# A change to a kernel

A Trainium2 kernel in raw Bass. Each change is traced through the code before it is run; then its result is given, and at the end why.

## The inputs

The reference program's inputs, by name, type and shape:

~~~text
L0_attn_x: float32 [8, 512, 128]
L0_attn_Wq: float32 [4, 128, 128]
L0_attn_bq: float32 [4, 128]
L0_attn_Wk: float32 [4, 128, 128]
L0_attn_bk: float32 [4, 128]
L0_attn_Wv: float32 [4, 128, 128]
L0_attn_bv: float32 [4, 128]
L0_attn_Wo: float32 [4, 128, 128]
L0_attn_bo: float32 [4, 128]
L0_attn_W1: float32 [4, 128, 512]
L0_attn_b1: float32 [4, 512]
L0_attn_W2: float32 [4, 512, 128]
L0_attn_b2: float32 [4, 128]
L0_attn_g1: float32 [4, 128]
L0_attn_be1: float32 [4, 128]
L0_attn_g2: float32 [4, 128]
L0_attn_be2: float32 [4, 128]
L0_attn_gf: float32 [128]
L0_attn_bef: float32 [128]
L0_ffn_router_w: float32 [128, 16]
L0_ffn_router_b: float32 [16]
L0_ffn_w_gate: float32 [16, 128, 176]
L0_ffn_w_up: float32 [16, 128, 176]
L0_ffn_w_down: float32 [16, 176, 128]
L0_ffn_sw_gate: float32 [128, 176]
L0_ffn_sw_up: float32 [128, 176]
L0_ffn_sw_down: float32 [176, 128]
L0_c: float32 [8, 128]
L0_wmod: float32 [128, 768]
~~~

## The kernel

This version passes the check below. Parts that the changes do not touch are left out, as marked.

~~~python
import numpy as np
import concourse.bass as bass
from concourse import mybir
from contextlib import ExitStack
F32 = mybir.dt.float32
BF16 = mybir.dt.bfloat16
U32 = mybir.dt.uint32
ALU = mybir.AluOpType
ACT = mybir.ActivationFunctionType
AXX = mybir.AxisListType.X
ds = bass.ds
P = 128
B, S, D = 8, 512, 128
L, H, HD, FF = 4, 16, 8, 512
NT = S // P
TILES = B * NT
EV = HD + 1
CW = EV * D
CB = CW // 3
SW = EV * H
# ... lines 21 to 23 left out
NB = 3 * D
# ... lines 25 to 33 left out
def wait(engine, sem, value):
    if isinstance(value, int) and value <= 0:
        return
    engine.wait_ge(sem, value)
def wait_apart(engine, sem, value, ready, *more):
    waits = ((sem, value),) + more
    for _, value in waits:
        if not isinstance(value, int):
            engine.compute_val(value)
    engine.wait_ge(ready, 1)
    for sem, value in waits:
        wait(engine, sem, value)
def adaln_block_kernel(nc, x, Wq, bq, Wk, bk, Wv, bv, Wo, bo, W1, b1, W2, b2, g1, be1, g2, be2, gf, bef,
                       router_w, router_b, w_gate, w_up, w_down, sw_gate, sw_up, sw_down, c, wmod, out):
    E = router_w.shape[1]
    F = w_gate.shape[2]
    FA, FB = P, F - P
# ... lines 51 to 54 left out
    CT = CAP // P
# ... lines 56 to 58 left out
    MODS = 6 * D
    x_v = x.rearrange("b (n p) d -> b p n d", p=P)
    out_v = out.rearrange("b (n p) d -> b p n d", p=P)
    mod_dram = nc.dram_tensor("mod_scratch", [B, MODS], F32, kind="Internal").ap()
# ... lines 63 to 66 left out
    with ExitStack() as ctx:
        def sb(name, shape, dt=F32):
            return ctx.enter_context(nc.sbuf_tensor(name, shape, dt))
        def sem(name):
            return ctx.enter_context(nc.semaphore(name))
        ident = sb("ident", [P, P])
# ... lines 73 to 98 left out
        csT = sb("csT", [P, B])
        table_use = sb("table_use", [P, 1])
        wmod_s = sb("wmod_s", [P, MODS])
        mod8 = sb("mod8", [B, MODS])
        gsign = sb("gsign", [B, 2, D])
        mod = sb("mod", [P, B, 6, D])
        x0 = sb("x0", [P, TILES, D])
        X = sb("X", [P, TILES, D])
        xs = sb("xs", [P, NT, D])
# ... lines 108 to 122 left out
        tot = sb("tot", [P, EV, H])
        rden = sb("rden", [P, H])
        att = sb("att", [P, D])
        attT = sb("attT", [P, P])
        y1 = sb("y1", [P, 2, D])
        st1 = sb("st1", [P, 2, 6])
        mv1 = sb("mv1", [P, 2, 2])
        var1 = sb("var1", [P, 2])
        rstd1 = sb("rstd1", [P, 2])
        shift1 = sb("shift1", [P, 2])
        xn1 = sb("xn1", [P, 2, D])
        xg1 = sb("xg1", [P, D])
        hT = sb("hT", [P, FC, S])
        y2 = sb("y2", [P, NT, D])
        st2 = sb("st2", [P, NT, 6])
        mv2 = sb("mv2", [P, NT, 2])
        var2 = sb("var2", [P, NT])
        rstd2 = sb("rstd2", [P, NT])
        less_mean2 = sb("less_mean2", [P, NT])
        shift2 = sb("shift2", [P, NT])
        xn2 = sb("xn2", [P, NT, D])
        xg2 = sb("xg2", [P, NT, D])
        ps = ctx.enter_context(nc.psum_tensor("ps", [P, 8, 512], F32))
        ps_cum = ps[:, 0:3, 0:CB]
        ps_qkv = ps[:, 3, 0:NB]
        ps_s = ps[:, 4, :]
        ps_h = ps[:, 5, :]
        ps_t = ps[:, 6, :]
# ... lines 151 to 157 stand in the diff
        bias_loaded = sem("bias_loaded")
        b1_loaded = sem("b1_loaded")
        qkv_loaded = sem("qkv_loaded")
        bias_split = sem("bias_split")
        mod_stored = sem("mod_stored")
        mod_loaded = sem("mod_loaded")
        consts_ready = sem("consts_ready")
        const_step = sem("const_step")
        setup_step = sem("setup_step")
        c_silu = sem("c_silu")
        mod_ps = sem("mod_ps")
        mod8_ready = sem("mod8_ready")
        bias_ready = sem("bias_ready")
        x_ready = sem("x_ready")
        names = """xs_load w1_load x1s_load
            xt_ps qkv_ps qt_ps cum_ps inter_ps att_t_ps wo_ps h_ps x1t_ps w2_ps
            xt_sb er_ready v_sb qt_sb att_t_sb gelu_done x1t_sb
            qk_ready p_done kvt_done kvm_ready red_done tot_done rden_done att_ready y1_done st1_done mv1_done
            var1_ready norm1_done y2_done st2_done mv2_done var2_ready norm2_done
            kv_ready rstd1_ready shift1_ready less_mean2_ready shift2_ready xg1_done x1_ready rstd2_ready xg2_done""".split()
        (xs_load, w1_load, x1s_load,
         xt_ps, qkv_ps, qt_ps, cum_ps, inter_ps, att_t_ps, wo_ps, h_ps, x1t_ps, w2_ps,
         xt_sb, er_ready, v_sb, qt_sb, att_t_sb, gelu_done, x1t_sb,
         qk_ready, p_done, kvt_done, kvm_ready, red_done, tot_done, rden_done, att_ready, y1_done, st1_done,
         mv1_done, var1_ready, norm1_done, y2_done, st2_done, mv2_done, var2_ready, norm2_done,
         kv_ready, rstd1_ready, shift1_ready, less_mean2_ready, shift2_ready, xg1_done, x1_ready, rstd2_ready, xg2_done) = [sem(n) for n in names]
        out_stored = sem("out_stored")
        def active(i, back):
            return not isinstance(i, int) or 0 <= i // NT - back < STEPS
        def layer_of(i, back):
            return ((i - NT * back) // NT) // B
        def row_of(i, back):
            return ((i - NT * back) // NT) % B
        def tile_of(i, back, n):
            return row_of(i, back) * NT + n
        def first(i):
# ... lines 194 to 208 stand in the diff
                body(i)
            for k in range(STEPS - 1, STEPS + 3):
                body(k * NT)
                for j in DRAIN[k - STEPS + 1]:
                    tail_step(j)
            for j in range(DRAIN[-1][-1] + 1, B + 3):
                tail_step(j)
                if j == ROUTE_AFTER:
                    route(0)
            route(1)
        Hr = x0
        hT_all = kv[:, :, :].rearrange("p n c -> p (n c)")[:, 0:TILES * D]
        f_st, g_st = (sb(f"{n}_st", [P, NT, 6]) for n in "fg")
        f_mean_var, g_mean_var = (sb(f"{n}_mean_var", [P, NT, 2]) for n in "fg")
        f_small, g_small = (sb(f"{n}_small", [P, 4, NT]) for n in "fg")
        z_st = sb("z_st", [P, NT, 6])
        z_mean_var = sb("z_mean_var", [P, NT, 2])
        z_small = sb("z_small", [P, 4, NT])
        z_xn = room[:, 0:S].rearrange("p (n d) -> p n d", n=NT)
        f_xn = ex[:, :, :].rearrange("p a c -> p (a c)").rearrange("p (n d) -> p n d", n=NT)
        g_xn = xT
        bef_ga = room[:, S:S + B * D].rearrange("p (b d) -> p b d", b=B)
        rw = sb("rw", [P, E])
        swg = sb("swg", [P, 3 * P])
        swd = sb("swd", [P, 2, D])
        sil_a, sil_b, hid_a, hid_b = (hT[:, j, :] for j in range(FC))
        ysh = sb("ysh", [P, NT, D])
        gh = xs
# ... lines 237 to 251 left out
        zrow = room[:, 3 * S:3 * S + CT * D]
# ... lines 253 to 267 left out
        tail_names = """z_stats z_mv z_var z_less_mean z_rstd z_shift z_norm z_scaled f_stats f_mv f_var f_less_mean f_rstd f_shift f_norm f_gain x2_ready gf_ga_ready bef_ga_ready
            x0_shifted g_stats g_mv g_var g_less_mean g_rstd g_shift g_norm g_scaled h_ready gh_done xh_ready
            sw_loaded ht_ps ht_sb lg_ps lg_sb shg_ps sil_done
            hid_done shd_ps ysh_done xsh_done lg_shift lg_exp route_step cnt_ready cnt_ps route_ready xe_zeroed zrow_ready
# ... lines 272 to 274 left out
        q = {n: sem(n) for n in tail_names}
# ... lines 276 to 284 left out
        def modulation(i, m):
            return mod[:, ds(i // NT, 1), m, :].to_broadcast([P, NT, D])
# ... lines 287 to 290 left out
        def rows(engine, body, step=NT, end=TILES):
            body(0)
            with engine.Fori(step, end, step) as i:
                body(i)
        def experts(engine, body):
            body(0, 0)
            with engine.Fori(1, E - 1, 2) as r:
                e = even(r - 1) + 1
                body(e, 1)
                body(e + 1, 0)
            body(E - 1, 1)
        def sp_tail(sp):
# ... lines 303 to 311 left out
            def expert_weights(e, par):
                wait(sp, q["ua_ps"], B + 2 * e - 2 if not isinstance(e, int) or e > 1 else 0)
# ... lines 314 to 349 left out
        def wide(a):
            return a.to_broadcast([P, NT, D])
        def dve_statistics(dve, b, name, source, st):
            wait(dve, q[name + "_mv"], b * NT)
            for n in range(NT):
                dve.bn_stats(st[:, n, :], source[:, b * NT + n, :]).then_inc(q[name + "_stats"], 1)
        def dve_moments(dve, b, name, st, mean_var):
            dve.wait_ge(q[name + "_stats"], (b + 1) * NT)
            wait(dve, q[name + "_norm"], b)
            for n in range(NT):
                dve.bn_aggr(mean_var[:, n, :], st[:, n, :]).then_inc(q[name + "_mv"], 1)
        def pool_root_and_shift(pool, b, name, mean_var, small):
            pool.wait_ge(q[name + "_mv"], (b + 1) * NT)
            wait(pool, q[name + "_norm"], b)
            pool.tensor_scalar(small[:, 0, :], mean_var[:, :, 1], LN_EPS, None, ALU.add).then_inc(q[name + "_var"], 1)
            pool.tensor_scalar(small[:, 1, :], mean_var[:, :, 0], -1.0, None, ALU.mult).then_inc(q[name + "_less_mean"], 1)
            pool.wait_ge(q[name + "_var"], b + 1)
            pool.tensor_tensor(small[:, 2, :], small[:, 0, :], halfneg[:, 0:NT], ALU.pow).then_inc(q[name + "_rstd"], 1)
            pool.wait_ge(q[name + "_rstd"], b + 1)
            pool.wait_ge(q[name + "_less_mean"], b + 1)
            pool.tensor_tensor(small[:, 3, :], small[:, 1, :], small[:, 2, :], ALU.mult).then_inc(q[name + "_shift"], 1)
        def act_normalise(act, b, name, source, small, xn, used):
            act.wait_ge(q[name + "_shift"], b + 1)
            wait(act, q[used], b)
            for n in range(NT):
                ins = act.activation(xn[:, n, :], source[:, b * NT + n, :], ACT.Identity, bias=small[:, 3, n:n + 1],
                                     scale=small[:, 2, n:n + 1])
            ins.then_inc(q[name + "_norm"], 1)
        def dve_head_step(dve, j):
# ... lines 379 to 385 stand in the diff
                dve_statistics(dve, j, "z", x0, z_st)
            if j > 0:
                dve.wait_ge(q["z_scaled"], j)
                dve.tensor_tensor(X[:, tile_rows(j - 1), :], X[:, tile_rows(j - 1), :], wide(mod[:, j - 1:j, 0, :]), ALU.add
                                  ).then_inc(x_ready, NT)
            if j < B:
                dve_moments(dve, j, "z", z_st, z_mean_var)
        def pool_head_step(pool, j):
            if j < B:
                pool_root_and_shift(pool, j, "z", z_mean_var, z_small)
        def act_head_step(act, j):
            if j < B:
                act_normalise(act, j, "z", x0, z_small, z_xn, "z_scaled")
        def dve_tail_step(dve, j):
            if 0 <= j - 1 < B:
                b = j - 1
                dve.wait_ge(q["f_norm"], b + 1)
                dve.wait_ge(q["gf_ga_ready"], 1)
                dve.tensor_tensor(X[:, tile_rows(b), :], f_xn[:, :, :], wide(mod[:, b:b + 1, 2, :]), ALU.mult).then_inc(q["f_gain"], 1)
            if j < B:
                dve.wait_ge(x_ready, LAST - TILES + (j + 1) * NT)
                dve_statistics(dve, j, "f", X, f_st)
            if 0 <= j - 1 < B:
                b = j - 1
                dve.wait_ge(q["x0_shifted"], b + 1)
                dve.wait_ge(q["f_gain"], b + 1)
                dve.tensor_tensor(X[:, tile_rows(b), :], X[:, tile_rows(b), :], x0[:, tile_rows(b), :], ALU.add).then_inc(q["x2_ready"], 1)
            if j < B:
                dve_moments(dve, j, "f", f_st, f_mean_var)
            if 0 <= j - 2 < B:
                b = j - 2
                dve.wait_ge(q["g_norm"], b + 1)
                dve.tensor_tensor(Hr[:, tile_rows(b), :], g_xn[:, :, :], wide(mod[:, b:b + 1, 4, :]), ALU.mult).then_inc(q["g_scaled"], 1)
            if 0 <= j - 1 < B:
                b = j - 1
                dve.wait_ge(q["x2_ready"], b + 1)
                dve_statistics(dve, b, "g", X, g_st)
            if 0 <= j - 2 < B:
                b = j - 2
                dve.wait_ge(q["g_scaled"], b + 1)
                dve.tensor_tensor(Hr[:, tile_rows(b), :], Hr[:, tile_rows(b), :], wide(mod[:, b:b + 1, 3, :]), ALU.add).then_inc(q["h_ready"], 1)
            if 0 <= j - 1 < B:
                dve_moments(dve, j - 1, "g", g_st, g_mean_var)
        def pool_tail_step(pool, j):
            if j < B:
                pool_root_and_shift(pool, j, "f", f_mean_var, f_small)
            if 0 <= j - 1 < B:
                pool_root_and_shift(pool, j - 1, "g", g_mean_var, g_small)
# ... lines 434 to 441 stand in the diff
                pool.wait_ge(q["bef_ga_ready"], 1)
                pool.tensor_tensor(mod[:, :, 2, :], mod[:, :, 2, :], gfb[:, 0:1, :].to_broadcast([P, B, D]), ALU.mult
                                   ).then_inc(q["gf_ga_ready"], 1)
            if k >= 2:
                if (k, s) == (2, 0):
                    pool.wait_ge(q["bef_ga_ready"], 1)
                b = NT * (k - 2) + s
                pool.wait_ge(q["z_norm"], b + 1)
                pool.tensor_tensor(x0[:, tile_rows(b), :], x0[:, tile_rows(b), :], wide(bef_ga[:, b:b + 1, :]), ALU.add).then_inc(q["x0_shifted"], 1)
        def act_tail_step(act, j):
            if j == 0:
                act.wait_ge(qk_ready, TILES * L)
                act.wait_ge(qkv_ps, TILES * L)
            if j < B:
                act_normalise(act, j, "f", X, f_small, f_xn, "f_gain")
            if 0 <= j - 1 < B:
                act_normalise(act, j - 1, "g", X, g_small, g_xn, "g_scaled")
            b = j - 3
            if 0 <= b < B:
                act.wait_ge(q["ht_ps"], b + 1)
                act.activation(hT_all[:, b * S:(b + 1) * S], ps[:, 3, :], ACT.Copy).then_inc(q["ht_sb"], 1)
                act.wait_ge(q["lg_ps"], b + 1)
                act.activation(lg[:, tile_rows(b), :].rearrange("p t e -> p (t e)"), ps[:, 0, 0:NT * E], ACT.Copy).then_inc(q["lg_sb"], 1)
        def pe_tail_step(pe, j):
            b = j - 3
            if not 0 <= b < B:
                return
            if b == 0:
# ... lines 470 to 474 left out
            for n in range(NT):
                mm = pe.transpose(ps[:, 3, n * P:(n + 1) * P], Hr[:, b * NT + n, :], ident[:, :])
            mm.then_inc(q["ht_ps"], 1)
            pe.wait_ge(q["ht_sb"], b + 1)
            wait(pe, q["lg_sb"], b)
            for n in range(NT):
                o = ps[:, 0, n * E:(n + 1) * E]
                pe.matmul(o, ones3[:, :], rb3, start=True, stop=False)
                mm = pe.matmul(o, hT_all[:, (b * NT + n) * P:(b * NT + n + 1) * P], rw[:, :], start=False, stop=True)
            mm.then_inc(q["lg_ps"], 1)
        route_steps = [0]
        def dve_route(dve, half):
# ... lines 487 to 492 left out
            def over_experts(a):
                return a.unsqueeze(2).to_broadcast([P, TH, E])
            def over_tiles(a):
                return a[:, :].unsqueeze(1).to_broadcast([P, TH, E])
            def twice(a):
                return a.unsqueeze(1).to_broadcast([P, 2, TH, E])
# ... lines 499 to 519 left out
            then(dve.tensor_tensor(tmp2[:, :, part], prob[:, :, part], rsum[:, part].unsqueeze(1).to_broadcast([P, 2, TH]), ALU.mult))
# ... lines 521 to 535 left out
        def act_route(act, half):
            part = slice(half * TH, (half + 1) * TH)
            act.wait_ge(q["lg_shift"], half + 1)
            act.activation(pr[:, part, :], ra[:, part, :], ACT.Exp).then_inc(q["lg_exp"], 1)
        def pe_route(pe, half):
# ... lines 541 to 549 left out
            for t in range(last_tile - 1):
                later = max(t + 1, first_tile)
                mm = pe.matmul(ps[:, 6, later * E:last_tile * E].rearrange("p (t e) -> p t e", e=E), ones_bf[:, :],
                               selb[:, t:t + 1, :].to_broadcast([P, last_tile - later, E]), start=False, stop=(t == last_tile - 2))
            mm.then_inc(q["cnt_ps"], 1)
        def pool_tail(pool):
            pool.wait_ge(q["xe_zeroed"], 16 * E)
            def indices(source, b, par, count):
                pool.tensor_copy(idx_s[:, par, :].rearrange("p (t k) -> p t k", k=2),
                                 source[:, ds(b * NT, NT), :]).then_inc(q["idx_ready"], 1)
# ... lines 560 to 578 left out
            def add_h(i):
# ... lines 580 to 582 left out
                pool.tensor_tensor(rows_of(X, i), rows_of(X, i), gh[:, :, :], ALU.add).then_inc(q["xh_ready"], 1)
# ... lines 584 to 600 left out
        def pe_tail(pe):
# ... lines 602 to 610 left out
            def shared_down(i):
# ... lines 612 to 614 left out
                for n in range(NT):
                    o = ps[:, 5, n * P:(n + 1) * P]
                    pe.matmul(o, hid_a[:, n * P:(n + 1) * P], swd[:, 0, :], start=True, stop=False)
                    mm = pe.matmul(o, hid_b[0:FB, n * P:(n + 1) * P], swd[0:FB, 1, :], start=False, stop=True)
                mm.then_inc(q["shd_ps"], 4)
# ... lines 620 to 627 left out
            def transposes(e, par):
                pe.wait_ge(xe_load[par], ((e - par) // 2 + 1) * 16)
                wait(pe, q["xet_sb"], e)
                for j in range(CT):
                    mm = pe.transpose(tile_bank[:, j // 4, (j % 4) * P:(j % 4 + 1) * P], xes[:, par, j * P:(j + 1) * P], ident[:, :])
                mm.then_inc(q["xet_ps"], 1)
# ... lines 634 to 638 left out
            def down(e, par):
# ... lines 640 to 643 left out
                for j in range(CT):
                    o = down_bank[:, j // 4, (j % 4) * P:(j % 4 + 1) * P]
                    pe.matmul(o, ehid_a[:, par, j * P:(j + 1) * P], ewd[:, par, 0, :], start=True, stop=False)
                    mm = pe.matmul(o, ehid_b[0:FB, par, j * P:(j + 1) * P], ewd[0:FB, par, 1, :], start=False, stop=True)
                mm.then_inc(q["ye_ps"], 1)
            pe.wait_ge(q["ysh_done"], TILES)
            transposes(0, 0)
            def expert(e, par):
                hidden(e, par, 0)
                if not isinstance(e, int) or e > 0:
                    down(e - 1, 1 - par)
                if not isinstance(e, int) or e < E - 1:
# ... lines 656 to 659 left out
        def act_tail(act):
# ... lines 661 to 685 left out
            def expert(e, par):
                gates(e, 0)
                if not isinstance(e, int) or e < E - 1:
                    turned(e + 1, 1 - par)
                gates(e, 1)
                if not isinstance(e, int) or e > 0:
# ... lines 692 to 694 left out
        def dve_tail(dve):
# ... lines 696 to 703 left out
            def shared_out(i):
# ... lines 705 to 709 left out
                dve.tensor_tensor(rows_of(X, i), rows_of(X, i), ysh[:, :, :], ALU.add).then_inc(q["xsh_done"], 4)
# ... lines 711 to 723 left out
            def expert(e, par):
                for half in range(2):
                    if half == 1 and (not isinstance(e, int) or e > 0):
# ... lines 727 to 739 left out
            def rows_15(r):
                b = even(r)
                for par in range(2):
                    base = (b + par) * NT
                    dve.wait_ge(gat[par], b * 64 + 128)
                    wait(dve, q["mixg_done"], b + par)
                    for n in range(NT):
                        dve.tensor_scalar(ymix[:, n, :], yg[:, par, 2 * n, :], wgt[:, 0, ds(base + n, 1)], None, ALU.mult
                                          ).then_inc(q["mix1_done"], 1)
                    for n in range(NT):
                        dve.wait_ge(q["mix1_done"], b * 4 + par * 4 + n + 1)
                        dve.scalar_tensor_tensor(out=ymix[:, n, :], in0=yg[:, par, 2 * n + 1, :], scalar=wgt[:, 1, ds(base + n, 1)],
                                                 in1=ymix[:, n, :], op0=ALU.mult, op1=ALU.add).then_inc(q["mix2_done"], 1)
                    dve.wait_ge(q["mix2_done"], b * 4 + par * 4 + 4)
                    wait(dve, out_store[par], b * 8)
                    dve.tensor_tensor(yout[:, par, :, :], ymix[:, :, :], mod[:, ds(b + par, 1), 5, :].to_broadcast([P, NT, D]), ALU.mult
                                      ).then_inc(q["mixg_done"], 1)
                    dve.wait_ge(q["mixg_done"], b + par + 1)
                    dve.tensor_tensor(yout[:, par, :, :], yout[:, par, :, :], X[:, ds(base, NT), :], ALU.add).then_inc(out_ready[par], 1)
            rows(dve, rows_15, 2, B)
        block = ctx.enter_context(nc.Block())
        @block.sync
        def _(sp):
            sp.dma_start(cT[:, :], c.rearrange("b d -> d b"), allow_slow_non_contiguous=True).then_inc(c_loaded, 16)
            sp.dma_start(wmod_s[:, :], wmod).then_inc(c_loaded, 16)
            sp.dma_start(x0[:, 0:NT, :], x_v[0]).then_inc(row0_loaded, 16)
            for n, w in enumerate((Wq, Wk, Wv)):
                sp.dma_start(wqkv[:, :, n * D:(n + 1) * D], w.rearrange("l k n -> k l n")).then_inc(qkv_loaded, 16)
            for b in range(1, B):
                sp.dma_start(x0[:, b * NT:(b + 1) * NT, :], x_v[b]).then_inc(x_loaded, 16)
# ... lines 770 to 785 stand in the diff
                                     g.rearrange("(a l) d -> a (l d)", a=1).to_broadcast([P, L * D])).then_inc(par_loaded, 16)
                    for n, g in enumerate((gf, bef)):
                        sp.dma_start(gfb[:, n, :], g.rearrange("(a d) -> a d", a=1).to_broadcast([P, D])).then_inc(par_loaded, 16)
                if k == 0:
                    sp.dma_start(w1[:, :, :], W1.rearrange("l k n -> k l n")).then_inc(w12_loaded, 16)
                    sp.dma_start(w2[:, :, :, :].rearrange("p l c n -> p (l c) n"),
                                 W2.rearrange("l (c p) n -> p (l c) n", p=P)).then_inc(w12_loaded, 16)
                    sp.dma_start(rw[:, :], router_w).then_inc(q["sw_loaded"], 16)
                    sp.dma_start(swg[:, 0:F], sw_gate).then_inc(q["sw_loaded"], 16)
                    sp.dma_start(swg[:, 2 * P:], sw_up[:, 0:FA]).then_inc(q["sw_loaded"], 16)
                    sp.dma_start(swg[:, P + HB:P + HB + FB], sw_up[:, FA:F]).then_inc(q["sw_loaded"], 16)
                    sp.dma_start(swd[:, 0, :], sw_down[0:FA, :]).then_inc(q["sw_loaded"], 16)
                    sp.dma_start(swd[0:FB, 1, :], sw_down[FA:F, :]).then_inc(q["sw_loaded"], 16)
                if k >= 0:
                    sp.wait_ge(q["zrow_ready"], 1)
# ... lines 801 to 807 stand in the diff
                    sp.dma_start(xs[:, :, :], X[:, ds(row, NT), :]).then_inc(xs_load, 16)
                if isinstance(i, int) and i < NT * NT:
                    first_loads(i // NT)
                if active(i, 2):
                    wait_apart(sp, x1_ready, i - 4, mod_stored)
                    wait(sp, x1t_ps, i - 8)
                    row = tile_of(i, 2, 0)
                    sp.dma_start(x1s[:, :, :], X[:, ds(row, NT), :]).then_inc(x1s_load, 16)
                    wait(sp, h_ps, i - 8)
                    if isinstance(i, int) and i == 2 * NT:
                        sp.wait_ge(w12_loaded, 16 * 2)
                    sp.dma_start(w1s[:, :], w1[:, ds(layer_of(i, 2), 1), :].rearrange("p a f -> p (a f)")
                                 ).then_inc(w1_load, 16)
            steps(sp, step, lambda j: None, lambda j: None, lambda half: None)
            sp_tail(sp)
        @block.gpsimd
        def _(pool):
            done = [0]
            def then(ins):
                done[0] += 1
                ins.then_inc(const_step, 1)
                pool.wait_ge(const_step, done[0])
            then(pool.memset(ident[:, :], 0.0))
            pool.affine_select(out=ident[:, :], in_=ident[:, :], compare_op=ALU.not_equal, fill=1.0, base=0,
                               pattern=[[-1, P]], channel_multiplier=1).then_inc(consts_ready, 1)
            then(pool.memset(tri[:, :], 1.0))
            pool.affine_select(out=tri[:, :], in_=tri[:, :], compare_op=ALU.is_ge, fill=0.0, base=0,
                               pattern=[[1, P]], channel_multiplier=-1).then_inc(consts_ready, 1)
            then(pool.memset(tri_before[:, :], 1.0))
# ... lines 837 to 863 left out
            def outer(i, n):
# ... lines 865 to 867 left out
                pool.tensor_tensor(
                    kv[:, n, :].rearrange("p (e h d) -> p e h d", e=EV, h=H),
                    qk[:, n, 1, :].rearrange("p (h d) -> p h d", h=H).unsqueeze(1).to_broadcast([P, EV, H, HD]),
                    v1[:, n, :, :].unsqueeze(3).to_broadcast([P, EV, H, HD]),
                    ALU.mult).then_inc(kv_ready, 1)
            def step(i):
                if isinstance(i, int) and i == NT:
                    pool.wait_ge(par_loaded, 16 * 7)
                for s in range(4):
# ... lines 877 to 898 left out
                    if active(i, 1):
# ... lines 900 to 904 left out
                        pool.tensor_tensor(X[:, ds(tile_of(i, 1, s), 1), :].rearrange("p a d -> p (a d)"), xg1[:, :],
                                           gains[:, 1, ds(layer, 1), :].rearrange("p a d -> p (a d)"), ALU.add).then_inc(x1_ready, 1)
                    if s == 3 and active(i, 3):
                        layer = layer_of(i, 3)
                        wait_apart(pool, norm2_done, i - 8, consts_ready)
                        pool.tensor_tensor(xg2[:, :, :], xn2[:, :, :],
                                           gains[:, 2, ds(layer, 1), :].to_broadcast([P, NT, D]), ALU.mult
                                           ).then_inc(xg2_done, 4)
                        wait_apart(pool, xg2_done, i - 8, consts_ready)
                        pool.tensor_tensor(X[:, ds(tile_of(i, 3, 0), NT), :], xg2[:, :, :],
                                           gains[:, 3, ds(layer, 1), :].to_broadcast([P, NT, D]), ALU.add
                                           ).then_inc(x_ready, 4)
                    if head_row(i, s):
                        pool_head_step(pool, head_row(i, s))
                    if isinstance(i, int) and 0 <= i < 4 * NT:
# ... lines 920 to 923 left out
        def _(pe):
            pe.wait_ge(c_silu, 1)
            pe.wait_ge(c_loaded, 32)
            for n in range(2):
                mm = pe.matmul(ps[0:B, n, 0:NB], csT[:, :], wmod_s[:, n * NB:(n + 1) * NB], start=True, stop=True)
            mm.then_inc(mod_ps, 1)
            pe.wait_ge(consts_ready, 16)
            def qkv(i, n):
                if isinstance(i, int) and i == 0 and n == 0:
# ... lines 933 to 941 left out
            def attend(T, n, t_bank_free):
                wait(pe, qk_ready, T + 1)
                wait(pe, *t_bank_free)
                pe.transpose(ps_t[:, 0:P], qk[:, n, 0, :], ident[:, :]).then_inc(qt_ps, 1)
                wait(pe, kv_ready, T + 1)
                wait(pe, p_done, T)
                for j in range(3):
                    mm = pe.matmul(ps_cum[:, j, :], tri[:, :], kv[:, n, j * CB:(j + 1) * CB], start=True, stop=True)
                mm.then_inc(cum_ps, 1)
                wait(pe, qt_sb, T + 1)
                wait(pe, tot_done, T)
                mm = pe.matmul(ps_s[:, 0:SW], ones3[:, :], eps3[:, :], start=True, stop=(n == 0))
                if n > 0:
                    wait(pe, kvm_ready, T)
                    mm = pe.matmul(ps_s[:, 0:SW], qT[:, :], kvm[:, :], start=False, stop=True)
                if n < NT - 1:
                    wait(pe, v_sb, T + 1)
                    mm = pe.matmul(ps_s[:, SW:2 * SW], qk[:, n, 1, :], v1[:, n, :, :].rearrange("p e h -> p (e h)"), start=True, stop=True)
                mm.then_inc(inter_ps, 1)
            def att_transpose(u):
                wait(pe, att_ready, u + 1)
                wait(pe, qt_sb, u + 2)
                pe.transpose(ps_t[:, 0:P], att[:, :], ident[:, :]).then_inc(att_t_ps, 1)
            def project(i, u, back):
                if isinstance(u, int) and u == 0:
# ... lines 967 to 973 left out
            def ffn_out(i, s, u):
                if isinstance(i, int) and i == 3 * NT and s == 0:
                    pe.wait_ge(w12_loaded, 16 * 2)
                layer = layer_of(i, 3)
                wait_apart(pe, gelu_done, i - 8, consts_ready, (y1_done, min(u, TILES * L) if isinstance(u, int) else u),
                           (y2_done, i - 12 + 2 * s))
                for m in range(2):
# ... lines 981 to 983 left out
                    for j in range(FC):
                        mm = pe.matmul(o, hT[:, j, n * P:(n + 1) * P], w2[:, ds(layer, 1), j, :].rearrange("p a c -> p (a c)"),
                                       start=False, stop=(j == FC - 1))
                    mm.then_inc(w2_ps, 1)
# ... lines 988 to 993 left out
            def step(i):
                for s in range(2):
                    T = i - 2 + s
                    u = T - 1
                    if s == 1 and active(i, 2):
                        wait(pe, x1s_load, (i - 4) * 4)
                        wait(pe, att_t_sb, (T - 1) if active(i, 1) else TILES * L)
                        for n in range(NT):
                            mm = pe.transpose(ps_t[:, n * P:(n + 1) * P], x1s[:, n, :], ident[:, :])
                        mm.then_inc(x1t_ps, 4)
                    if active(i, 0):
                        qkv(i, 2 * s)
                    if active(i, 1):
                        attend(T, 2 + s, (att_t_sb, T - 1) if s == 0 or not active(i, 2) else (x1t_sb, i - 4))
                    if active(i, 0):
                        qkv(i, 2 * s + 1)
                    if active(i, 1):
                        att_transpose(u)
                    if active(i, 3):
                        ffn_out(i, s, u)
                    if active(i, 1):
                        project(i, u, 1)
                for s in range(2):
                    T = i + s
                    u = T - 1
                    if active(i, 2):
                        ffn_in(i, 2 * s)
                    if active(i, 0):
                        t_free = (xt_sb, i + 8) if s == 1 and active(i, -1) else (att_t_sb, T - 1)
                        attend(T, s, t_free)
                    if active(i, s == 0):
                        att_last = not active(i, 0)
                        if att_last:
                            wait(pe, att_ready, u + 1)
                            wait(pe, x1t_sb, i - 4)
                            wait(pe, att_t_sb, u)
                            pe.transpose(ps_t[:, 0:P], att[:, :], ident[:, :]).then_inc(att_t_ps, 1)
                        else:
                            att_transpose(u)
                    if active(i, 2):
                        ffn_in(i, 2 * s + 1)
# ... lines 1035 to 1047 stand in the diff
        @block.scalar
        def _(act):
            act.wait_ge(c_loaded, 32)
            act.activation(csT[:, :], cT[:, :], ACT.Silu).then_inc(c_silu, 1)
            act.dma_start(bias_f[0:1, 0:E], router_b.rearrange("(a d) -> a d", a=1)).then_inc(bias_loaded, 16)
            rows_each = L * D // 32
            for n, v in enumerate((bq, bk, bv, bo, b2)):
                act.dma_start(bias_f[1 + n * rows_each:1 + (n + 1) * rows_each, :], v.rearrange("l (a d) -> (l a) d", d=32)
# ... lines 1056 to 1061 stand in the diff
                wait(act, qk_ready, i + n - 1)
                act.activation(ex[:, n % 2, :], ps_qkv[:, 0:2 * D], ACT.Exp)
                act.activation(rl[:, n % 2, :], ps_qkv[:, 0:2 * D], ACT.Relu).then_inc(er_ready, 1)
                wait(act, kv_ready, i + n - 3)
                wait(act, inter_ps, i + n - 3)
                act.activation(v1[:, n, 0:HD, :].rearrange("p e h -> p h e"),
                               ps_qkv[:, 2 * D:3 * D].rearrange("p (h e) -> p h e", h=H), ACT.Copy).then_inc(v_sb, 1)
            def q_out(T):
                wait(act, qt_ps, T + 1)
                wait(act, inter_ps, T)
                act.activation(qT[:, :], ps_t[:, 0:P], ACT.Copy).then_inc(qt_sb, 1)
            def att_out(u):
                wait(act, att_t_ps, u + 1)
                wait(act, wo_ps, u)
                act.activation(attT[:, :], ps_t[:, 0:P], ACT.Copy).then_inc(att_t_sb, 1)
            def fetch_table(function):
                act.activation(table_use[:, :], csT[:, 0:1], function)
            def gelu(i, j):
                wait(act, h_ps, i - 8 + j + 1)
                if j == 0:
                    wait(act, w2_ps, i - 8)
                    if isinstance(i, int) and i == 2 * NT:
                        act.wait_ge(b1_loaded, 16)
                layer = layer_of(i, 2)
                act.activation(hT[:, j, :], ps_h, ACT.Gelu, bias=b1c[:, ds(layer, 1), j]).then_inc(gelu_done, 1)
            def norm1(w, par):
                wait(act, shift1_ready, w + 1)
                wait(act, xg1_done, w - 1)
                act.activation(xn1[:, par, :], y1[:, par, :], ACT.Identity, bias=shift1[:, par:par + 1],
                               scale=rstd1[:, par:par + 1]).then_inc(norm1_done, 1)
            def norm2(i):
                wait(act, xg2_done, i - 12)
                wait(act, shift2_ready, i - 8)
                for n in range(NT):
                    act.activation(xn2[:, n, :], y2[:, n, :], ACT.Identity, bias=shift2[:, n:n + 1],
                                   scale=rstd2[:, n:n + 1]).then_inc(norm2_done, 1)
            def step(i):
                for s in range(2):
                    T = i - 2 + s
                    if s == 1 and active(i, 2):
                        wait(act, x1t_ps, i - 4)
                        wait(act, h_ps, i - 8)
                        act.activation(x1T[:, :], ps_t[:, :], ACT.Copy).then_inc(x1t_sb, 4)
                    if active(i, 1):
                        q_out(T)
                    if active(i, 0):
                        qkv_out(i, 2 * s)
                        qkv_out(i, 2 * s + 1)
# ... lines 1110 to 1117 stand in the diff
                    T = i + s
                    if active(i, 0):
                        q_out(T)
                    if active(i, 2):
                        gelu(i, 2 * s)
                    if s == 1 and active(i, 3):
                        norm2(i)
                    if active(i, s == 0):
                        att_out(T - 1)
                    if active(i, 1) and s == 1:
                        norm1(i + s - 2, s % 2)
                    if active(i, 2):
                        gelu(i, 2 * s + 1)
                    if s == 1 and active(i, 0) and active(i, 2):
                        fetch_table(ACT.Exp)
                    if s == 0 and active(i, -1):
                        wait(act, xt_ps, i + 8)
                        wait(act, qkv_ps, i + 4)
                        act.activation(xT[:, :, :].rearrange("p n t -> p (n t)"), ps_t[:, :], ACT.Copy).then_inc(xt_sb, 4)
                    if active(i, 1) and s == 0:
                        norm1(i + s - 2, s % 2)
                    if s == 0 and head_row(i, 1):
                        act_head_step(act, head_row(i, 1))
            steps(act, step, lambda j: act_head_step(act, j), lambda j: act_tail_step(act, j), lambda half: act_route(act, half))
            act_tail(act)
        @block.vector
        def _(dve):
            done = [0]
            def then(ins):
                done[0] += 1
                ins.then_inc(setup_step, 1)
                dve.wait_ge(setup_step, done[0])
            dve_head_step(dve, 0)
            dve.wait_ge(mod_ps, 1)
            for n in range(2):
                last = dve.tensor_copy(mod8[:, n * NB:(n + 1) * NB], ps[0:B, n, 0:NB])
                then(last)
            m3 = mod8[:, :].rearrange("b (g m d) -> b g m d", g=2, m=3)
            then(dve.tensor_scalar(m3[:, :, 1, :], m3[:, :, 1, :], 1.0, None, ALU.add))
            then(dve.tensor_scalar(gsign[:, :, :], m3[:, :, 2, :], 0.0, 2.0, ALU.is_ge, ALU.mult))
            then(dve.tensor_scalar(gsign[:, :, :], gsign[:, :, :], -1.0, None, ALU.add))
# ... lines 1159 to 1165 stand in the diff
                dve.tensor_copy(bias_parts[:, r, :], bias_f[:, :]).then_inc(bias_split, 1)
# ... lines 1167 to 1172 stand in the diff
                wait(dve, kv_ready, i + n - 3)
                dve.scalar_tensor_tensor(out=qk[:, n, :, :].rearrange("p a d -> p (a d)"), in0=ex[:, n % 2, :], scalar=1.0, in1=rl[:, n % 2, :],
                                         op0=ALU.min, op1=ALU.add).then_inc(qk_ready, 1)
            def weigh(T, n):
                wait(dve, cum_ps, T + 1)
                dve.tensor_tensor(prod[:, :].rearrange("p (b e c) -> p b e c", b=3, e=3),
                                  ps_cum.rearrange("p b (e c) -> p b e c", e=3),
                                  qk[:, n, 0, :].unsqueeze(1).unsqueeze(1).to_broadcast([P, 3, 3, D]),
                                  ALU.mult).then_inc(p_done, 1)
            def outputs(T, n):
                wait(dve, inter_ps, T + 1)
                if n == 0:
                    dve.tensor_tensor(kvm[:, :], ps_s[:, SW:2 * SW], headmask[:, :, :].rearrange("p e h -> p (e h)"), ALU.mult).then_inc(kvm_ready, 1)
                elif n < NT - 1:
                    dve.tensor_tensor(kvt[:, :], ps_s[:, SW:2 * SW], headmask[:, :, :].rearrange("p e h -> p (e h)"), ALU.mult).then_inc(kvt_done, 2)
                wait(dve, p_done, T + 1)
                dve.tensor_reduce(red[:, :], prod[:, :].rearrange("p (c d) -> p c d", d=HD), AXX, ALU.add).then_inc(red_done, 1)
                if 0 < n < NT - 1:
                    wait(dve, kvt_done, T + 1 if n == 1 else T + 2)
                    dve.tensor_tensor(kvm[:, :], kvm[:, :], kvt[:, :], ALU.add).then_inc(kvm_ready, n)
                wait(dve, red_done, T + 1)
                dve.tensor_tensor(tot[:, :, :].rearrange("p e h -> p (e h)"), red[:, :], ps_s[:, 0:SW], ALU.add).then_inc(tot_done, 1)
                wait(dve, tot_done, T + 1)
                dve.reciprocal(rden[:, :], tot[:, HD, :]).then_inc(rden_done, 1)
                wait(dve, rden_done, T + 1)
                wait(dve, att_t_ps, T)
                dve.tensor_tensor(att[:, :].rearrange("p (h e) -> p h e", h=H),
                                  tot[:, 0:HD, :].rearrange("p e h -> p h e"),
                                  rden[:, :].unsqueeze(2).to_broadcast([P, H, HD]), ALU.mult).then_inc(att_ready, 1)
            def ffn_residual(i, s, u):
                wait(dve, norm2_done, i - 12)
                for m in range(2):
# ... lines 1205 to 1207 left out
                    dve.tensor_tensor(y2[:, n, :], ps_y[:, m * D:(m + 1) * D],
                                      X[:, ds(tile_of(i, 3, n), 1), :].rearrange("p a d -> p (a d)"), ALU.add).then_inc(y2_done, 1)
# ... lines 1210 to 1219 left out
            def att_residual(i, u, back, n, par):
                wait(dve, wo_ps, u + 1)
                wait(dve, norm1_done, u - 1)
                dve.tensor_tensor(y1[:, par, :], ps_y[:, 2 * D:3 * D],
                                  X[:, ds(tile_of(i, back, n), 1), :].rearrange("p a d -> p (a d)"), ALU.add).then_inc(y1_done, 1)
# ... lines 1225 to 1230 left out
            def step(i):
                for s in range(4):
# ... lines 1233 to 1256 left out
                    if head_row(i, s):
                        dve_head_step(dve, head_row(i, s))
# ... lines 1259 to 1280 left out
~~~

## The check

Each version is built for the chip and then run in the instruction-level simulator with its race detector on. The run must end, and the outputs must be finite and agree with the reference within bounds. A version can fail by a data race, a semaphore race, a deadlock, NaN or inf, wrong values, a read of memory that it has not written, or a refusal by the build. The simulator fills memory that was never written with NaN and refuses most reads of bytes that still belong to an earlier tile. The race detector takes semaphore waits and drains, with what follows from them, as order. Queue order serves between TensorE's matmuls and transposes, except in the row-tile case below; on another engine it does not order a compute instruction's write after an earlier compute instruction's read, whatever the distance. It also counts as data races, when nothing orders them, two engines on one PSUM bank and 32-partition quadrant, reads included; two matmuls from different row tiles of one tiling mode into one bank and quadrant; and two Pool instructions in which different Q7 cores both read or both write the same 16 partitions, the cores being counted from each operand's start partition. A wait on an engine's compute instruction covers its earlier compute instructions. Most reads of SBUF or PSUM bytes last written under another tensor's name are refused, padding included.

## Change 1, to the kernel above

~~~diff
--- before.py
+++ after.py
@@ -151,7 +151,7 @@
         ps_y = ps[:, 7, :]
         x_loaded = sem("x_loaded")
         row0_loaded = sem("row0_loaded")
-        mod0_loaded = sem("mod0_loaded")
+        mod01_loaded = sem("mod01_loaded")
         c_loaded = sem("c_loaded")
         par_loaded = sem("par_loaded")
         w12_loaded = sem("w12_loaded")
@@ -194,15 +194,18 @@
             return i // NT * NT
         ROUTE_AFTER = 7
         DRAIN = ((), (0,), (1,), (2,))
+        def is_first(i):
+            return isinstance(i, int) and i == -NT
         def head_row(i, s):
+            if isinstance(i, int) and i == s == 0:
+                return 2
             if isinstance(i, int) and 0 <= i < 3 * NT and s in (1, 3):
                 return 3 + 2 * (i // NT) + (s == 3)
             return None
         def steps(engine, body, head_step, tail_step, route):
             head_step(0)
+            body(-NT)
             head_step(1)
-            body(-NT)
-            head_step(2)
             for k in range(4):
                 body(k * NT)
             with engine.Fori(4 * NT, (STEPS - 1) * NT, NT) as i:
@@ -379,7 +382,7 @@
             if j > 0:
                 b = j - 1
                 dve.wait_ge(q["z_norm"], b + 1)
-                dve.wait_ge(mod_loaded if b else mod0_loaded, 16 * (B - 1) if b else 16)
+                dve.wait_ge(mod01_loaded if b < 2 else mod_loaded, 16)
                 dve.tensor_tensor(X[:, tile_rows(b), :], z_xn[:, :, :], wide(mod[:, b:b + 1, 1, :]), ALU.mult).then_inc(q["z_scaled"], 1)
             if j < B:
                 dve.wait_ge(x_loaded if j else row0_loaded, 16 * (B - 1) if j else 16)
@@ -434,8 +437,8 @@
         def shift_input(pool, k, s):
             if (k, s) == (0, 1):
                 pool.wait_ge(par_loaded, 16 * 7)
-                pool.wait_ge(mod0_loaded, 16)
-                pool.wait_ge(mod_loaded, 16 * (B - 1))
+                pool.wait_ge(mod01_loaded, 16)
+                pool.wait_ge(mod_loaded, 16)
                 pool.tensor_tensor(bef_ga[:, :, :], mod[:, :, 2, :], gfb[:, 1:2, :].to_broadcast([P, B, D]), ALU.mult
                                    ).then_inc(q["bef_ga_ready"], 1)
             if (k, s) == (0, 3):
@@ -770,16 +773,17 @@
             sp.wait_ge(mod8_ready, 1)
             sp.dma_start(mod_dram, mod8[:, :]).then_inc(mod_stored, 16)
             sp.wait_ge(mod_stored, 16)
-            sp.dma_start(mod[:, 0, :, :].rearrange("p m d -> p (m d)"), mod_dram[0:1, :].to_broadcast([P, MODS])
-                         ).then_inc(mod0_loaded, 16)
+            sp.dma_start(mod[:, 0:2, :, :].rearrange("p b m d -> p (b m d)"),
+                         mod_dram[0:2, :].rearrange("(a b) n -> a (b n)", a=1).to_broadcast([P, 2 * MODS])
+                         ).then_inc(mod01_loaded, 16)
             sp.wait_ge(bias_split, 3)
             for r in range(3):
                 sp.dma_start(bias3[r:r + 1, :], bias_parts[:, r, :]).then_inc(bias_ready, 16)
             def first_loads(k):
                 if k == -1:
-                    for b in range(1, B):
-                        sp.dma_start(mod[:, b, :, :].rearrange("p m d -> p (m d)"), mod_dram[b:b + 1, :].to_broadcast([P, MODS])
-                                     ).then_inc(mod_loaded, 16)
+                    sp.dma_start(mod[:, 2:B, :, :].rearrange("p b m d -> p (b m d)"),
+                                 mod_dram[2:B, :].rearrange("(a b) n -> a (b n)", a=1).to_broadcast([P, (B - 2) * MODS])
+                                 ).then_inc(mod_loaded, 16)
                     sp.dma_start(wo[:, :, :], Wo.rearrange("l k n -> k l n")).then_inc(par_loaded, 16)
                     for n, g in enumerate((g1, be1, g2, be2)):
                         sp.dma_start(gains[:, n, :, :].rearrange("p l d -> p (l d)"),
@@ -801,7 +805,7 @@
                     for e in range(k * E // NT, (k + 1) * E // NT):
                         sp.dma_start(xe_tiles[e], zrow[:, :]).then_inc(q["xe_zeroed"], 16)
             def step(i):
-                if active(i, -1):
+                if active(i, -1) and not is_first(i):
                     wait_apart(sp, x_ready, i + 8, mod_stored)
                     wait(sp, xt_ps, i + 4)
                     row = tile_of(i, -1, 0)
@@ -1035,13 +1039,17 @@
                     if active(i, s == 0):
                         project(i, u, 1 if s == 0 else 0)
                     if s == 0 and active(i, -1):
-                        wait(pe, xs_load, (i + 8) * 4)
+                        source = X if is_first(i) else xs
+                        if is_first(i):
+                            pe.wait_ge(x_ready, NT)
+                        else:
+                            wait(pe, xs_load, (i + 4) * 4)
                         if active(i, 1):
                             wait(pe, att_t_sb, u + 1)
                         elif active(i, 0):
                             wait(pe, qt_sb, i + 1)
                         for n in range(NT):
-                            mm = pe.transpose(ps_t[:, n * P:(n + 1) * P], xs[:, n, :], ident[:, :])
+                            mm = pe.transpose(ps_t[:, n * P:(n + 1) * P], source[:, n, :], ident[:, :])
                         mm.then_inc(xt_ps, 4)
             steps(pe, step, lambda j: None, lambda j: pe_tail_step(pe, j), lambda half: pe_route(pe, half))
             pe_tail(pe)
@@ -1056,6 +1064,7 @@
                               ).then_inc(bias_loaded, 16)
             act.dma_start(b1c[:, :, :].rearrange("p l c -> p (l c)"), b1.rearrange("l (c p) -> p (l c)", p=P),
                           allow_slow_non_contiguous=True).then_inc(b1_loaded, 16)
+            act.activation(table_use[:, :], csT[:, 0:1], ACT.Exp)
             act.wait_ge(consts_ready, 16)
             def qkv_out(i, n):
                 wait(act, qkv_ps, i + n + 1)
@@ -1110,8 +1119,10 @@
                     if active(i, 1):
                         att_out(T - 1)
                         norm1(i + s - 4, s % 2)
-                    if s == 0 and head_row(i - NT if isinstance(i, int) else i, 3):
-                        act_head_step(act, head_row(i - NT, 3))
+                    if isinstance(i, int):
+                        j = head_row(i - NT, 3) if s == 0 else head_row(i, 0)
+                        if j:
+                            act_head_step(act, j)
                 if active(i, 0) and active(i, 2):
                     fetch_table(ACT.Gelu)
                 for s in range(2):
@@ -1159,7 +1170,6 @@
             then(dve.tensor_tensor(m3[:, :, 2, :], m3[:, :, 2, :], gsign[:, :, :], ALU.mult))
             dve.scalar_tensor_tensor(out=m3[:, :, 2, :], in0=m3[:, :, 2, :], scalar=0.25, in1=gsign[:, :, :],
                                      op0=ALU.max, op1=ALU.mult).then_inc(mod8_ready, 1)
-            dve.memset(zrow[:, :], 0.0).then_inc(q["zrow_ready"], 1)
             then(dve.memset(bias_f[0:1, E:2 * E], 0.0))
             dve.wait_ge(bias_loaded, 16 * 6)
             for r in range(3):
@@ -1167,6 +1177,7 @@
                 dve.wait_ge(bias_split, r + 1)
                 if r < 2:
                     then(dve.tensor_tensor(bias_f[:, :], bias_f[:, :], bias_parts[:, r, :], ALU.subtract))
+            dve.memset(zrow[:, :], 0.0).then_inc(q["zrow_ready"], 1)
             def feature_map(i, n):
                 wait(dve, er_ready, i + n + 1)
                 wait(dve, inter_ps, i + n - 3)
~~~

### Trace

1. The hunks in the diff's order.
- `mod0_loaded` becomes `mod01_loaded`.
- `is_first` is new. `head_row` returns 2 for `i == s == 0`, and `steps` now runs head 0, body(-4), head 1, body(0).
- `dve_head_step` uses `mod01_loaded` for rows 0 and 1 and `mod_loaded` at 16 for the rest.
- `shift_input` takes the same two counts.
- SP loads `mod` rows 0:2 in one DMA and rows 2:8 in another.
- SP skips the `xs` load at i=-4.
- PE transposes `X` directly at i=-4 and afterwards waits `(i + 4) * 4` on `xs_load`.
- ACT gains an Exp activation, `csT` to `table_use`, in its setup.
- ACT's first half calls `head_row(i, 0)` at s=1.
- DVE moves the `zrow` memset after the bias split.

2. The `mod` loads. `mod[:, 0:2, :, :]` is contiguous along a partition, 2*768 fp32 elements. The source view `(a b) n -> a (b n)` with a=1 has 1536 elements broadcast over 128 partitions. The second DMA moves 6*768 = 4608 elements. Each semaphore gets a single 16, and the printed waits ask for 16. DVE rows 0 and 1 need the first DMA and rows 2 to 7 need the second. Pool waits on both before it reads all of `mod[:, :, 2, :]`. Any use in the unprinted lines cannot be checked, but the printed counts agree.

3. Does the order head 0, body(-4), head 1 deadlock? In body(-4), PE waits `x_ready >= 4`, and ACT waits `xt_ps >= 4` for the `xT` copy. `x_ready` reaches 4 in DVE head 1, which needs `z_norm >= 1` (ACT head 0, before ACT's body(-4)) and `mod01_loaded` (SP, after `mod8_ready`, which DVE raises earlier). At -4, DVE and Pool have no active work in the printed parts. DVE head 1 then waits for row 1's statistics and `z_norm >= 1` only. PE transposes, ACT copies, and ACT then normalises row 1 with `z_scaled >= 1` already met. No cycle.

4. Row 2 in body(0). DVE head 2 needs `z_norm >= 2`, given by ACT head 1 before ACT's body(0). Pool does roots for row 2 at s=0. ACT normalises row 2 at s=1, after `qkv_out(0, 3)`, which waits `qk_ready >= 2`. DVE head 3 at s=1 needs `z_norm >= 3`, so feature map 1 must come before it on DVE. The lines that place the feature maps are left out. Nothing printed makes a cycle: DVE head 2 waits on nothing that ACT does in body(0).
At i=4, ACT's s=0 gives `head_row(0, 3)` = 4, and s=1 gives `head_row(4, 0)` = None. At i=8 it gives 6, and at i=12 it gives 8, which does nothing since j < B fails. Each row occurs once.

5. The `xs` counts. At i=0 SP waits `x_ready >= 8` and `xt_ps >= 4`, then loads row 1, so `xs_load` = 16. PE at i=0 waits (0+4)*4 = 16. At i=4 SP waits `xt_ps >= 8`, which covers PE's read of row 1, and PE waits 32. In the dynamic loop the same offsets hold, and `is_first` of a register is False. The counts close.

6. The direct `X` read. PE reads tiles 0 to 3 of `X`, written by DVE in head 1, whose `tensor_tensor` carries `.then_inc(x_ready, NT)`, and PE waits for 4. No other increment can come first, since Pool's `x_ready` increment needs `active(i, 3)`. The next write of `X` row 0 is Pool's `x1` write, behind `norm1_done`, `y1_done` and `wo_ps`, which is a later PE instruction, so a wait on it covers the transposes. PSUM bank 6 has no earlier user. DVE's reads of banks 0 and 1 (the modulation product) precede `x_ready` on DVE and were waited for through `then`, so PE's later `ps_cum` writes are still ordered.

7. The `zrow` memset covers `room` from column 3*512 = 1536. `z_xn` takes 0 to 511 and `bef_ga` takes 512 to 1535, so neither overlaps. SP waits `zrow_ready >= 1` before reading it. The split loop keeps its own waits. Moving the memset removes no order that a printed line uses.

8. The new ACT instruction. The sequence on ACT is:
`act.activation(csT[:, :], cT[:, :], ACT.Silu).then_inc(c_silu, 1)`
then the DMA starts for `router_b`, the five bias vectors and `b1c`, then
`act.activation(table_use[:, :], csT[:, 0:1], ACT.Exp)`
then `act.wait_ge(consts_ready, 16)`.
Operands: `table_use` and `csT` are both SBUF fp32 [P, 1], legal for ACT. Who writes `csT[:, 0:1]`? The Silu just before, on the same engine.
Is there a wait between write and read? All lines from the Silu to the Exp are printed. They hold no `wait_ge` and no drain. `c_silu` is waited on by PE only. The wait on `consts_ready` comes after the read.
Could the DMA starts order it? They are triggers on ACT's queue, and none waits for the Silu or touches `csT`.

9. Does queue order suffice on ACT? The Trainium skill's Vector engine page reports stale same-engine reads after writes without a semaphore, and names a ScalarE accumulator output used as the next op's `scale` among the measured cases. The check takes only waits and drains as order and grants queue order to TensorE alone. Between Silu and Exp stand only ACT's DMA starts, and distance gives no order in any case. The existing `fetch_table` calls read the same `csT` only after waits that follow from PE's work behind `c_silu`. The new early call has no such chain.
So the write of `csT` and the read of its column 0 are unordered. The result in `table_use` is never used, so values would not show it, but the access pair is there on every schedule.

10. Later writes of `table_use` by `fetch_table` follow many waits that depend on later ACT instructions, so the write-after-write closes.

11. Weighing. The head reordering, the merged DMAs, the `xs` counts and the direct `X` transpose all close on printed lines, with one unseen DVE placement. The single fault found is the Exp table prefetch reading `csT` behind the Silu with no wait on `c_silu`. It sits in the setup, is met first, and does not depend on timing. The forecast is a data race on `csT`, with a residual chance that the detector lets an in-order ACT read after write through.

Verdict before the run: it fails with a data race (chance of passing: 20 in 100).

### Result

The version failed with a data race.

~~~text
RaceCondition: Single-core race (core 0)
READ(csT) without proper synchronization with prior op WRITE(csT) which is Activation instruction #1, but this READ is only synchronized with Activation instructions through #0.
Prior Instruction I-3274 : ACT Activation wait:S[c_loaded]>=32 out=[dt.float32@csT_set:[[8, 128], [1, 8]]] in=[dt.float32@cT_set:[[8, 128], [1, 8]], 0, 1, 0] func=ActivationFunctionType.Silu  update:S[c_silu]++1
Current Instruction I-3282 : ACT Activation out=[dt.float32@table_use_set:[[1, 128], [1, 1]]] in=[dt.float32@csT_set:[[8, 128], [1, 1]], 0, 1, 0] func=ActivationFunctionType.Exp 
~~~

## Trying a fix

Steps 8 and 9 found this fault: I-3282, the new Exp, reads `csT` while synchronized only through Activation #0, and I-3274, the Silu, is #1. The repair supplies a completion wait on `c_silu`, which the Silu already raises to 1, directly before the Exp.

~~~diff
--- before.py
+++ after.py
@@ -1065,4 +1065,5 @@
             act.dma_start(b1c[:, :, :].rearrange("p l c -> p (l c)"), b1.rearrange("l (c p) -> p (l c)", p=P),
                           allow_slow_non_contiguous=True).then_inc(b1_loaded, 16)
+            act.wait_ge(c_silu, 1)
             act.activation(table_use[:, :], csT[:, 0:1], ACT.Exp)
             act.wait_ge(consts_ready, 16)
~~~

The Silu raises `c_silu` to 1 on completion, so the wait orders its write before the Exp reads `csT`. The Silu precedes the wait and needs only `c_loaded`, so no cycle arises; the count does not change and PE still sees 1. Later table fetches read `csT` behind the same wait. The remaining risk is a second fault in the reordered head, where the DVE placement of the feature maps is not printed. The patch should likely pass. Chance of passing: 86 in 100.

The patched version passed the check.

The run confirms that the added wait clears the race and that no second fault lay behind it in the simulator; the patched version was not run on a chip. The patch cures the fault: the Silu's write is complete before the Exp reads. The early fetch stays. The other hunks passed together, none tested alone. Another mend, not run, would be to let the Exp read `cT[:, 0:1]`, which the Silu does not write and which ACT's wait on `c_loaded` already covers.

## Why change 1 failed

The deciding rule is the check's: waits and drains make order, and queue order serves only TensorE. Before the change, the printed `fetch_table` calls were the only ACT instructions after the Silu that used that column, far later, behind waits that rest on PE work after PE's wait on `c_silu`.

On a chip the read may be stale: the Trainium skill's Vector engine page measures stale same-engine reads, a ScalarE accumulator output among them, though not this pair. `table_use` receives a discarded value in every printed use, so the output would likely be unharmed; not run.

The trace in hindsight. Steps 8 and 9 decided it. Step 3 leaves out that DVE head 1, before it raises `x_ready`, also waits for `x_loaded` at 16 * 7. SP starts those loads before its wait on `mod8_ready`, so the finding of no cycle stands.

The counts of steps 2, 5 and 7 recompute: 1536 and 4608 elements, `xs_load` 16 then 32, `zrow` from column 1536. Step 6's statement that PSUM bank 6 has no earlier user holds for the printed lines.

Step 4 rested on left-out feature-map lines, and step 2 left unseen uses of `mod` open. The patched version, which differs from the failing one only by the wait, shows that neither fails in the simulator, and likewise for the head order and the direct `X` transpose. Step 11's residual doubt about the detector is settled by the failing run.

To carry over. When an activation is added on ScalarE, an early table fetch with a dummy input included, check who wrote its input: if an earlier ScalarE instruction wrote it, a wait that rests on that instruction's completion, directly or through another engine, or a drain must stand between them.
